# A change to a kernel

A Trainium2 kernel in raw Bass. Each change is traced through the code before it is run; then its result is given, and at the end why.

## The reference

~~~python
import numpy as np
import jax
import jax.numpy as jnp
def _softmax(x, axis=-1):
    return jax.nn.softmax(x, axis=axis)
def _gelu(x):
    return jax.nn.gelu(x, approximate=True)
def _silu(x):
    return jax.nn.silu(x)
def _sigmoid(x):
    return jax.nn.sigmoid(x)
def _layernorm(x, axis=-1, eps=1e-05):
    m = jnp.mean(x, axis=axis, keepdims=True)
    v = jnp.var(x, axis=axis, keepdims=True)
    return (x - m) / jnp.sqrt(v + eps)
def _scatter_add(tgt, idx, src, axis=0):
    return tgt.at[idx].add(src)
def _segment_sum(src, seg, n):
    return jax.ops.segment_sum(src, seg, n)
kernel_name = 'mk_seq_preln_d1_jaxref_r8_d7b363'
def setup_inputs(seed: int=0):
    np.random.seed(seed)
    _w = jnp.asarray
    def _L0_attn_setup():
        import jax, jax.numpy as jnp
        import numpy as np
        NUM_HEADS = 16
        DIM = 128
        key = jax.random.key(seed)
        kx, kwq, kbq, kwk, kbk = jax.random.split(key, 5)
        B, N, C = (2, 256, DIM)
        s = 1.0 / np.sqrt(C)
        return {'x': jax.random.normal(kx, (B, N, C), dtype=jnp.float32), 'Wq': jax.random.normal(kwq, (C, C), dtype=jnp.float32) * s, 'bq': jax.random.normal(kbq, (C,), dtype=jnp.float32) * 0.01, 'Wk': jax.random.normal(kwk, (C, C), dtype=jnp.float32) * s, 'bk': jax.random.normal(kbk, (C,), dtype=jnp.float32) * 0.01}
    _L0_attn_in = _L0_attn_setup()
    def _L0_ffn_setup():
        import jax, jax.numpy as jnp
        import numpy as np
        D_MODEL = 128
        N_EXPERTS = 8
        TOP_K = 2
        FFN_HIDDEN = 4 * D_MODEL
        key = jax.random.key(seed)
        ks = jax.random.split(key, 6)
        def xavier(k, shape):
            fan_in, fan_out = (shape[-2], shape[-1])
            lim = jnp.sqrt(6.0 / (fan_in + fan_out))
            return jax.random.uniform(k, shape, jnp.float32, -lim, lim)
        x = jax.random.normal(ks[0], (4, 256, D_MODEL), jnp.float32)
        w_gate = xavier(ks[1], (N_EXPERTS, D_MODEL))
        W1 = xavier(ks[2], (N_EXPERTS, D_MODEL, FFN_HIDDEN))
        b1 = jnp.zeros((N_EXPERTS, FFN_HIDDEN), jnp.float32)
        W2 = xavier(ks[3], (N_EXPERTS, FFN_HIDDEN, D_MODEL))
        b2 = jnp.zeros((N_EXPERTS, D_MODEL), jnp.float32)
        return {'x': x, 'w_gate': w_gate, 'W1': W1, 'b1': b1, 'W2': W2, 'b2': b2}
    _L0_ffn_in = _L0_ffn_setup()
    _d = {'L0_attn_x': _L0_attn_in['x'], 'L0_attn_Wq': _L0_attn_in['Wq'], 'L0_attn_bq': _L0_attn_in['bq'], 'L0_attn_Wk': _L0_attn_in['Wk'], 'L0_attn_bk': _L0_attn_in['bk'], 'L0_ffn_w_gate': _L0_ffn_in['w_gate'], 'L0_ffn_W1': _L0_ffn_in['W1'], 'L0_ffn_b1': _L0_ffn_in['b1'], 'L0_ffn_W2': _L0_ffn_in['W2'], 'L0_ffn_b2': _L0_ffn_in['b2']}
    _x0 = _d['L0_attn_x']
    _d['L0_attn_x'] = jax.random.normal(jax.random.fold_in(jax.random.key(seed), 1), (4, 512, 128), dtype=_x0.dtype)
    del _x0
    return _d
def reference(L0_attn_x, L0_attn_Wq, L0_attn_bq, L0_attn_Wk, L0_attn_bk, L0_ffn_w_gate, L0_ffn_W1, L0_ffn_b1, L0_ffn_W2, L0_ffn_b2):
    def _L0_attn_ref(x, Wq, bq, Wk, bk):
        import jax, jax.numpy as jnp
        import numpy as np
        NUM_HEADS = 16
        DIM = 128
        B, N, C = x.shape
        H = NUM_HEADS
        Dh = C // H
        q = (x @ Wq + bq).reshape(B, N, H, Dh).transpose(0, 2, 1, 3)
        k = (x @ Wk + bk).reshape(B, N, H, Dh).transpose(0, 2, 1, 3)
        v = k
        scale = C ** (-0.5)
        attn = jnp.einsum('bhnd,bhmd->bhnm', q, k) * scale
        attn = jax.nn.softmax(attn, axis=-1)
        out = jnp.einsum('bhnm,bhmd->bhnd', attn, v)
        return out.transpose(0, 2, 1, 3).reshape(B, N, C)
    def _L0_ffn_ref(x, w_gate, W1, b1, W2, b2):
        import jax, jax.numpy as jnp
        import numpy as np
        D_MODEL = 128
        N_EXPERTS = 8
        TOP_K = 2
        FFN_HIDDEN = 4 * D_MODEL
        B, S, D = x.shape
        flat_x = x.reshape(-1, D)
        gate = jax.nn.softmax(flat_x @ w_gate.T, axis=-1)
        topk_scores, topk_idx = jax.lax.top_k(gate, TOP_K)
        cw = (jax.nn.one_hot(topk_idx, N_EXPERTS, dtype=flat_x.dtype) * topk_scores[..., None]).sum(axis=1)
        h = jax.nn.gelu(jnp.einsum('td,edh->teh', flat_x, W1) + b1, approximate=False)
        y = jnp.einsum('teh,ehd->ted', h, W2) + b2
        out = jnp.einsum('ted,te->td', y, cw)
        return out.reshape(B, S, D)
    x = L0_attn_x
    x = x + _L0_attn_ref(_layernorm(x, axis=-1), L0_attn_Wq, L0_attn_bq, L0_attn_Wk, L0_attn_bk)
    x = x + _L0_ffn_ref(_layernorm(x, axis=-1), L0_ffn_w_gate, L0_ffn_W1, L0_ffn_b1, L0_ffn_W2, L0_ffn_b2)
    return x
_drawn_inputs = setup_inputs
def setup_inputs(seed=0):
    import zlib
    import numpy as np
    out = dict(_drawn_inputs(seed))
    spreads = {'L0_ffn_b1': (0.0, 0.1), 'L0_ffn_b2': (0.0, 0.1)}
    factors = {'L0_attn_bq': 37.686, 'L0_attn_bk': 3.684}
    for name, (base, spread) in spreads.items():
        noise = np.random.default_rng([zlib.crc32(name.encode()), seed]).standard_normal(out[name].shape)
        drawn = base * np.exp(spread * noise) if base else spread * noise
        out[name] = jnp.asarray(drawn.astype(out[name].dtype))
    for name, factor in factors.items():
        out[name] = (out[name] * factor).astype(out[name].dtype)
    return out
~~~

## The kernel

This version passes the check below. Parts that the changes do not touch are left out, as marked.

~~~python
from contextlib import ExitStack
import numpy as np
import concourse.bass as bass
from concourse import mybir
ALU = mybir.AluOpType
ACT = mybir.ActivationFunctionType
AX = mybir.AxisListType
F32 = mybir.dt.float32
F16 = mybir.dt.float16
U32 = mybir.dt.uint32
I32 = mybir.dt.int32
P = 128
WSCALE = 64.0
EPS = 1e-5
def preln_attention_moe(nc, x, wq, bq, wk, bk, w_gate, W1, b1, W2, b2, out):
    B, N, C = x.shape
    H, Dh = 16, C // 16
    E, _, F = W1.shape
    T = N // P
    G = H // 4
    HC = F // P
    NB = 23
    SLOTS_F = NB * P
    NQ = 6
    NF = B // 2
# ... lines 26 to 33 stand in the diff
        def sb(name, shape, dt):
            return ctx.enter_context(nc.sbuf_tensor(name, shape, dt))
        def psum(name, shape, dt):
            return ctx.enter_context(nc.psum_tensor(name, shape, dt))
        def sem(name):
            return ctx.enter_context(nc.semaphore(name))
        xs = [nc.dram_tensor(f"xs{f}", [SLOTS_F, 2 * ROW], F16, kind="Internal").ap() for f in range(NF)]
        yt = [nc.dram_tensor(f"yt{f}", [TOKS + SLOTS_F, C], F32, kind="Internal").ap() for f in range(NF)]
        ident = sb("ident", [P, P], F32)
        ident16 = sb("ident16", [P, P], F16)
        iota8 = sb("iota8", [P, E], F32)
# ... lines 45 to 51 stand in the diff
        wqk = sb("wqk", [P, 2 * C], F32)
# ... lines 53 to 65 stand in the diff
        ve = sb("ve", [P, 2, T], F32)
        rstd = sb("rstd", [P, 2, T], F32)
        minus = sb("minus", [P, 2, T], F32)
        shift = sb("shift", [P, 2, T], F32)
        xn = sb("xn", [P, 2, T, C], F32)
        xT = sb("xT", [P, N], F32)
        qkf = sb("qkf", [P, T, 2 * C], F32)
        q_aug = sb("q_aug", [P, 2, T, H, 32], F16)
        k_aug = sb("k_aug", [P, T, H, 32], F16)
        v_aug = sb("v_aug", [P, 2, T, H, 32], F32)
        qT0 = sb("qT0", [P, 2, G, N], F16)
        qT1 = sb("qT1", [P, 2, N], F16)
        kT = sb("kT", [P, G, N], F16)
        kTm = sb("kTm", [P, 2, G, 4, N], F16)
# ... lines 80 to 82 left out
        att = sb("att", [P, T, C], F32)
        x1 = sb("x1", [P, B, T, C], F32)
# ... lines 85 to 120 left out
        xg32 = sb("xg", [P, 8, ROW], F32)
        xg = xg32[:, :, :].bitcast(F16)
        xgT = sb("xgT", [P, 2, 4, 2, P], F16)
        grid_i = xgT[:, :, :, :, :].rearrange("p q j a n -> p (q j a n)").bitcast(I32)
        iota8i = grid_i[:, 0:E]
        thr_i = grid_i[:, E:5 * E].rearrange("p (e k) -> p e k", k=4)
# ... lines 127 to 136 stand in the diff
        AV = psum("AV", [P, N], F32)
        MISC = psum("MISC", [P, N], F32)
        MISC16 = MISC[:, :].bitcast(F16)
        SM16 = [s[:, :].bitcast(F16) for s in SM]
        ST16 = [ST[:, 1, i, :].bitcast(F16) for i in range(2)]
        UP = [ST[:, 0, i, :] for i in range(2)]
# ... lines 143 to 145 left out
        s_rows = sem("s_rows")
        s_wf = [sem("s_w1"), sem("s_w2")]
        s_bst = sem("s_bst")
        s_zero = sem("s_zero")
        s_fill = sem("s_fill")
        s_grid = sem("s_grid")
        s_wz = sem("s_wz")
# ... lines 153 to 158 stand in the diff
        x_in = [sem(f"x_in{b}") for b in range(B)]
        ln_ve = [sem("ln1_ve"), sem("ln2_ve")]
        ln_rstd = [sem("ln1_rstd"), sem("ln2_rstd")]
        ln_done = [sem("ln1_done"), sem("ln2_done")]
        misc_full = sem("misc_full")
        misc_free = sem("misc_free")
# ... lines 165 to 193 left out
        xg_in = [sem("xg_in0"), sem("xg_in1")]
        dest_done = sem("dest_done")
# ... lines 196 to 201 stand in the diff
        yg_in = [sem(f"yg_in{b}") for b in range(B)]
        res_done = sem("res_done")
        out_dma = sem("out_dma")
        dve_chain = sem("dve_chain")
# ... lines 206 to 212 stand in the diff
        W_SLOTS = (0, 1, 2, 7, 8, 9, 12, 13)
        def blocks_after(b):
            return range(NF * NB) if b == B - 1 else range(0)
        def steps(b):
            return NF * NB + LAG if b == B - 1 else 0
        def ring_sent(gq):
            return 16 * sum(group_len(k) for k in range(gq % 3, gq + 1, 3) if k // NQ == gq // NQ)
        def group_of(v):
            return NQ * (v // NB) + v % NB // 4
        def group_len(gq):
            return 4 if gq % NQ < NQ - 1 else NB - 4 * (NQ - 1)
# ... lines 224 to 248 left out
        def misc_of_step(b, i):
            todo = blocks_after(b)
# ... lines 251 to 262 left out
        misc_no = {job: n for n, job in enumerate(misc_order)}
# ... lines 264 to 274 left out
        def _(sp):
            sp.dma_start(xt[:, 0, :, :], x[0].rearrange("(t p) c -> p t c", p=P)).then_inc(x_in[0], 16)
            sp.dma_start(wqk[:, 0:C], wq).then_inc(s_w, 16)
            sp.dma_start(wqk[:, C:2 * C], wk).then_inc(s_w, 16)
# ... lines 279 to 289 stand in the diff
                else:
                    sp.wait_ge(exp_done, PAIRS * (b - 1))
                    sp.wait_ge(sm_max, SM_N * (b - 1))
                if b == 0:
                    sp.wait_ge(kT_done, n + 1)
                else:
                    sp.wait_ge(misc_free, misc_no["k", b, n] + 1)
                gs = slice(2 * n, 2 * n + 2)
                for j in range(4):
                    sp.dma_start(kTm[32 * j:32 * j + 32, b % 2, gs, j, :], kT[32 * j:32 * j + 32, gs, :]).then_inc(km_in[n], 16)
            def load_slots(gq):
                f, q = gq // NQ, gq % NQ
                sp.wait_ge(scat, 16 * 8 * 2 * (f + 1))
                if gq >= 2:
                    sp.wait_ge(misc_full, misc_no["xg", gq - 2] + 1)
                    sp.wait_ge(dest_done, gq - 1)
                js = slice(4 * q, 4 * q + group_len(gq))
                sp.dma_start(xg[:, 4 * (gq % 2):4 * (gq % 2) + group_len(gq), :],
                             xs[f].rearrange("(j p) c -> p j c", p=P)[:, js, :]).then_inc(xg_in[gq % 2], 16)
            def fetch_weights(v):
# ... lines 310 to 323 stand in the diff
                    sp.wait_ge(y_sent[f][r], ring_sent(NQ * f + 3 + r))
                rows_b = slice(2 * N * (b % 2), 2 * N * (b % 2) + 2 * N)
                sp.dma_start(yg[:, b, :, :, :], yt[f][rows_b, :].rearrange("(t p r) c -> p t r c", p=P, r=2)).then_inc(yg_in[b], 16)
            def store_out(b):
                sp.wait_ge(res_done, b + 1)
                sp.dma_start(out[b].rearrange("(t p) c -> p t c", p=P), x1[:, b, :, :]).then_inc(out_dma, 16)
# ... lines 330 to 337 stand in the diff
                    js = slice(j0, min(j0 + 8, NB))
# ... lines 339 to 344 stand in the diff
                    for n in range(2):
                        spread_k(b + 1, n)
            for gq in range(2):
                load_slots(gq)
            for v in range(RW):
                fetch_weights(v)
            for v in blocks_after(B - 1):
                if v + RW in blocks_after(B - 1):
                    fetch_weights(v + RW)
# ... lines 354 to 366 left out
            sp.wait_ge(out_dma, 16 * B)
        @block.gpsimd
        def _(pool):
            chain = [0]
            def link(ins):
                chain[0] += 1
                ins.then_inc(pool_chain, 1)
                pool.wait_ge(pool_chain, chain[0])
# ... lines 375 to 383 left out
            def add_out(b, g):
                pool.wait_ge(misc_free, misc_no["out", b, g] + 1)
                cols_g = slice(32 * g, 32 * g + 32)
                pool.tensor_tensor(x1[:, b, :, cols_g], xt[:, b % 3, :, cols_g], att[:, :, cols_g], ALU.add).then_inc(x1_done, 1)
            link(pool.memset(ident[:, :], 0.0))
            pool.memset(neg_half[:, :], -0.5).then_inc(s_const, 1)
            pool.affine_select(out=ident[:, :], in_=ident[:, :], compare_op=ALU.not_equal, fill=1.0,
                               base=0, pattern=[[-1, P]], channel_multiplier=1).then_inc(s_const, 1)
            pool.wait_ge(s_const, 2)
            pool.tensor_copy(ident16[:, :], ident[:, :]).then_inc(s_const, 1)
# ... lines 394 to 398 left out
            pool.iota(iota8i[:, :], pattern=[[1, E]], base=0, channel_multiplier=0)
            pool.iota(thr_i[:, :, :], pattern=[[0, E], [P, 4]], base=0, channel_multiplier=0)
# ... lines 401 to 418 stand in the diff
            pool.memset(kTm[:, 1, :, :, :], 0.0).then_inc(s_kTm, 1)
            def lo_part(b, n):
                pool.wait_ge(aug_hi, 5 * b + 2 * n + 1)
                qb = q_aug[:, b % 2, :, :, :]
                dst, hi, c0 = [(k_aug[:, :, :, 16:24], k_aug[:, :, :, 0:8], C), (qb[:, :, :, 8:16], qb[:, :, :, 0:8], 0)][n]
                pool.tensor_tensor(dst, qkf[:, :, c0:c0 + C].rearrange("p t (h d) -> p t h d", d=Dh), hi,
                                   ALU.subtract).then_inc(aug_lo, 1)
            def rest_w1(i):
# ... lines 427 to 439 stand in the diff
            def scatter(b, k):
                r, t = k % 2, k // 2
# ... lines 442 to 446 left out
                pool.indirect_dma_start(out=xs[b // 2], out_offset=bass.IndirectOffsetOnAxis(ap=pos[:, b, r, t:t + 1], axis=0),
                                        in_=x2s[:, t, :], in_offset=None,
                                        bounds_check=SLOTS_F - 1).then_inc(scat, 16)
            def send_results(gq):
                f, q = gq // NQ, gq % NQ
                pool.wait_ge(yev_done, gq + 1)
                pool.wait_ge(dest_done, gq + 1)
                for j in range(group_len(gq)):
                    pool.indirect_dma_start(out=yt[f], out_offset=bass.IndirectOffsetOnAxis(ap=dest[:, f, 4 * q + j:4 * q + j + 1], axis=0),
                                            in_=ysb[:, gq % 3, j, :], in_offset=None,
# ... lines 457 to 473 left out
            for b in range(1, B):
# ... lines 475 to 483 left out
                if b == 1:
                    inv_sqrt(3, 0)
# ... lines 486 to 491 stand in the diff
            scatter_all(3)
            for gq in range(NF * NQ):
                send_results(gq)
        @block.scalar
        def _(act):
            qv = qkf[:, :, 0:C].rearrange("p t (h d) -> p t h d", d=Dh)
            kv = qkf[:, :, C:2 * C].rearrange("p t (h d) -> p t h d", d=Dh)
            def hi_part(b, n):
                if b == 0:
                    act.wait_ge(qk_done, 2)
                else:
                    act.wait_ge(misc_free, misc_no["pr", b, 1] + 1)
# ... lines 504 to 508 left out
                dst, src = [(k_aug[:, :, :, 0:8], kv), (k_aug[:, :, :, 8:16], kv), (qb[:, :, :, 0:8], qv),
                            (qb[:, :, :, 16:24], qv), (vb[:, :, :, 0:8], kv)][n]
                act.activation(dst, src, ACT.Copy).then_inc(aug_hi, 1)
            def first_kT(n):
                act.wait_ge(kT_full, n + 1)
                act.activation(kT[:, 2 * n:2 * n + 2, :].rearrange("p g n -> p (g n)"), SM16[n],
                               ACT.Copy).then_inc(kT_done, 1)
            def take_kT(b, n):
                act.wait_ge(misc_full, misc_no["k", b, n] + 1)
                act.wait_ge(km_in[n], 64 * b)
                act.activation(kT[:, 2 * n:2 * n + 2, :].rearrange("p g n -> p (g n)"), MISC16,
                               ACT.Copy).then_inc(misc_free, 1)
            def take_xT(b):
                act.wait_ge(misc_full, misc_no["x", b] + 1)
                act.activation(xT[:, :], MISC[:, :], ACT.Copy).then_inc(misc_free, 1)
            def take_qT(b, n):
                act.wait_ge(misc_full, misc_no["q", b, n] + 1)
                act.activation(qT0[:, b % 2, 2 * n:2 * n + 2, :].rearrange("p g n -> p (g n)"), MISC16,
                               ACT.Copy).then_inc(misc_free, 1)
            def ln_apply(b, ln):
# ... lines 529 to 533 left out
                for t in range(T):
                    act.activation(xn[:, ln, t, :], src[:, t, :], ACT.Identity, scale=rstd[:, ln, t:t + 1],
                                   bias=shift[:, ln, t:t + 1]).then_inc(ln_done[ln], 1)
            def take_qr(b, g):
                act.wait_ge(misc_full, misc_no["qr", b, g] + 1)
                act.activation(qT1[:, g % 2, :], MISC16[:, 0:N], ACT.Copy).then_inc(misc_free, 1)
            for n in range(4):
                hi_part(0, n)
            for n in range(2):
# ... lines 543 to 567 stand in the diff
            def take_x2(b):
                act.wait_ge(misc_full, misc_no["x2", b] + 1)
                act.activation(x2f[:, :], MISC[:, :], ACT.Copy).then_inc(misc_free, 1)
# ... lines 571 to 573 left out
                act.activation(x2s[:, :, 0:C], xn[:, 1, :, :], ACT.Copy).then_inc(x2hi_done, 1)
            def take_logits(b):
                act.wait_ge(misc_full, misc_no["lg", b] + 1)
                if b >= 1:
                    act.wait_ge(chosen_done, b)
                act.activation(lgs[:, :, :].rearrange("p t e -> p (t e)"), MISC[:, 0:T * E], ACT.Copy).then_inc(misc_free, 1)
            def take_ranks(b):
                act.wait_ge(misc_full, misc_no["rk", b] + 1)
                if b >= 1:
                    act.wait_ge(pos_done, b)
                act.activation(ranks[:, :], MISC[:, 64:136], ACT.Copy).then_inc(misc_free, 1)
            def split_w1(e):
                act.wait_ge(s_wf[0], 16)
# ... lines 587 to 609 stand in the diff
                if job[0] == "q":
                    take_qT(job[1], job[2])
                if job[0] == "k":
# ... lines 613 to 620 stand in the diff
                    take_logits(job[1])
                if job[0] == "rk":
                    take_ranks(job[1])
            def take_av(gg):
                act.wait_ge(av_step, 4 * (gg + 1))
                act.activation(avs[:, gg % 2, :], AV[:, :], ACT.Copy).then_inc(av_done, 1)
            def weights(b, s, pr):
# ... lines 628 to 631 left out
                act.activation(probs[:, n % 4, :, :], ST[:, n % 2, :, :], ACT.Exp, scale=SCALE).then_inc(exp_done, 1)
            for b in range(B):
                todo = blocks_after(b)
                for s in slots(b):
# ... lines 636 to 648 left out
                        ln_apply(b - 1, 1)
                    if b == 0 and s in W_SLOTS:
# ... lines 651 to 658 stand in the diff
                        take_av(G * b + s // 4 - 1)
                for i in range(steps(b)):
                    for v in todo[i:i + 1]:
# ... lines 662 to 668 left out
                    for v in todo[i - LAG - 1:i - LAG] if i > LAG else []:
                        if v + 1 == group_first(group_of(v)) + group_len(group_of(v)):
                            take_y(group_of(v))
                for v in todo[steps(b) - LAG - 1:] if b else []:
                    if v + 1 == group_first(group_of(v)) + group_len(group_of(v)):
                        take_y(group_of(v))
        @block.vector
        def _(dve):
            chain = [0]
            def link(ins):
                chain[0] += 1
                ins.then_inc(dve_chain, 1)
                dve.wait_ge(dve_chain, chain[0])
# ... lines 682 to 691 left out
            def first_apply():
                dve.wait_ge(ln_rstd[0], 1)
                for t in range(T):
                    dve.tensor_scalar(xn[:, 0, t, :], xt[:, 0, t, :], mv[:, 0, t, 0:1], rstd[:, 0, t:t + 1],
                                      ALU.subtract, ALU.mult).then_inc(ln_done[0], 1)
            def first_add_bias(n):
                dve.wait_ge(qk_full, n + 1)
                dve.tensor_tensor(qkf[:, 2 * n:2 * n + 2, :], SM[n][:, :].rearrange("p (t c) -> p t c", t=2),
                                  bqk[:, :].unsqueeze(1).broadcast_to([P, 2, 2 * C]), ALU.add).then_inc(qk_done, 1)
            def add_bias(b, n):
                dve.wait_ge(misc_full, misc_no["pr", b, n] + 1)
                dve.wait_ge(aug_hi, 5 * b)
                dve.wait_ge(aug_lo, 2 * b)
                dve.tensor_tensor(qkf[:, 2 * n:2 * n + 2, :], MISC[:, :].rearrange("p (t c) -> p t c", t=2),
                                  bqk[:, :].unsqueeze(1).broadcast_to([P, 2, 2 * C]), ALU.add).then_inc(misc_free, 1)
            def first_lo_part(n):
                dve.wait_ge(aug_hi, 2 * n + 1)
                qb = q_aug[:, 0, :, :, :]
                dst, hi, c0 = [(k_aug[:, :, :, 16:24], k_aug[:, :, :, 0:8], C), (qb[:, :, :, 8:16], qb[:, :, :, 0:8], 0)][n]
                dve.tensor_tensor(dst, qkf[:, :, c0:c0 + C].rearrange("p t (h d) -> p t h d", d=Dh), hi,
                                  ALU.subtract).then_inc(aug_lo, 1)
# ... lines 713 to 727 left out
            def take_out(b, g):
                dve.wait_ge(misc_full, misc_no["out", b, g] + 1)
                ot = MISC[:, :].rearrange("p (t j r) -> p t j r", t=T, r=32)
                link(dve.reciprocal(rden[:, g % 2, :, :], ot[:, :, :, 8]))
                cols_g = slice(32 * g, 32 * g + 32)
                dve.tensor_tensor(att[:, :, cols_g].rearrange("p t (j d) -> p t j d", d=Dh),
# ... lines 734 to 739 stand in the diff
                dve.wait_ge(misc_free, misc_no["lg", b] + 1)
                for t in range(T):
# ... lines 742 to 751 left out
            def choose(b):
                for r in range(2):
                    last = dve.tensor_tensor(pickd[:, r, :, :], iota8[:, :].unsqueeze(1).broadcast_to([P, T, E]),
# ... lines 755 to 759 left out
                dve.tensor_tensor(lsh[:, :, :], top[:, :, :], per_tile(top[:, :, 0], E), ALU.subtract).then_inc(lg_shift, 1)
# ... lines 761 to 763 left out
            def count_new(b):
                dve.wait_ge(misc_free, misc_no["rk", b] + 1)
# ... lines 766 to 815 left out
            def name_rows(gq):
# ... lines 817 to 819 left out
                link(dve.tensor_tensor(same[:, f, js], xg32[:, ring, C + 1], exp_f[:, f, js], ALU.is_equal))
                link(dve.tensor_tensor(same[:, f, js], xg32[:, ring, C], same[:, f, js], ALU.subtract))
# ... lines 822 to 838 left out
            def empty_misc(job):
                if job[0] == "pr":
# ... lines 841 to 846 stand in the diff
            def second_stats(b):
                dve.wait_ge(x1_done, G * (b + 1))
# ... lines 849 to 908 left out
            for b in range(B):
                todo = blocks_after(b)
# ... lines 911 to 927 left out
                        for gq in range(2):
                            name_rows(gq)
# ... lines 930 to 935 stand in the diff
                    if i == 3:
                        top_values(b)
# ... lines 938 to 950 left out
                    for v in todo[i:i + 1]:
                        gq = group_of(v)
                        if v == group_first(gq) + 3 - (group_len(gq) == 3) and gq + 2 < NF * NQ:
# ... lines 954 to 960 left out
        def _(pe):
# ... lines 962 to 985 left out
            def score_max(b, m):
# ... lines 987 to 990 left out
                if b >= 1 and m % 32 == 0:
                    pe.wait_ge(misc_free, misc_no["q", b, m // 32] + 1)
# ... lines 993 to 1015 left out
            def score_pair(b, s, pr):
# ... lines 1017 to 1020 left out
                if c == 0:
                    pe.wait_ge(misc_free, misc_no["qr", b, g] + 1)
# ... lines 1023 to 1048 left out
            def turn_x2(b):
                for t in range(T):
                    pe.wait_ge(ln_done[1], T * b + t + 1)
                    last = pe.transpose(MISC[:, P * t:P * t + P], xn[:, 1, t, :], ident[:, :])
                return last
            def logits(b):
                pe.wait_ge(misc_free, misc_no["x2", b] + 1)
                for t in range(T):
                    last = pe.matmul(MISC[:, E * t:E * t + E], x2f[:, P * t:P * t + P], cols[:, :], start=True, stop=True)
                return last
            expert = {}
            def pick_expert(v):
# ... lines 1061 to 1063 left out
                expert[v] = pe.value_load(exp_i[0:1, f, j:j + 1], min_val=0, max_val=E - 1)
            def up(v):
                gq, j = group_of(v), v % NB % 4
                pe.wait_ge(w_in[v % RW], 16 * (v // RW + 1))
                if j == 0:
                    pe.wait_ge(misc_free, misc_no["xg", gq] + 1)
# ... lines 1070 to 1079 stand in the diff
                last.then_inc(up_full, 1)
# ... lines 1081 to 1097 stand in the diff
                flat = chosen[:, :, :].rearrange("p t e -> p (t e)")
                pe.matmul(MISC[:, 64:64 + T * E], tri[:, :], flat, start=True, stop=False)
                for d in range(1, T):
                    pe.matmul(MISC[:, 64 + E * d:64 + E * T], ones[:, :], flat[:, 0:E * (T - d)], start=False, stop=(d == T - 1))
                for t in range(T):
                    last = pe.matmul(MISC[:, 128:128 + E], ones[:, :], chosen[:, t, :], start=(t == 0), stop=(t == T - 1))
                return last
            def fill_misc(job):
                pe.wait_ge(misc_free, misc_no[job])
                if job[0] == "x":
                    last = turn_x(job[1], MISC)
                if job[0] == "pr":
                    pe.wait_ge(misc_free, misc_no["x", job[1]] + 1)
                    project(2 * job[2], MISC)
                    last = project(2 * job[2] + 1, MISC)
                if job[0] == "k":
                    last = turn_k(job[1], job[2], MISC16)
                if job[0] == "q":
                    last = turn_q(job[1], job[2], MISC16)
# ... lines 1117 to 1120 left out
                if job[0] == "xg":
# ... lines 1122 to 1128 left out
                last.then_inc(misc_full, 1)
# ... lines 1130 to 1138 left out
                project(2 * n + 1, SM[n]).then_inc(qk_full, 1)
            for n in range(2):
# ... lines 1141 to 1148 stand in the diff
            for b in range(B):
                for s in slots(b):
# ... lines 1151 to 1170 left out
                todo = blocks_after(b)
# ... lines 1172 to 1198 left out
~~~

## The check

Each version is built for the chip and then run in the instruction-level simulator with its race detector on. The run must end, and the outputs must be finite and agree with the reference within bounds. A version can fail by a data race, a semaphore race, a deadlock, NaN or inf, wrong values, a read of memory that it has not written, or a refusal by the build. The simulator fills memory that was never written with NaN and refuses most reads of bytes that still belong to an earlier tile. The race detector takes semaphore waits and drains, with what follows from them, as order. Queue order serves between TensorE's matmuls and transposes, except in the row-tile case below; on another engine it does not order a compute instruction's write after an earlier compute instruction's read, whatever the distance. It also counts as data races, when nothing orders them, two engines on one PSUM bank and 32-partition quadrant, reads included; two matmuls from different row tiles of one tiling mode into one bank and quadrant; and two Pool instructions in which different Q7 cores both read or both write the same 16 partitions, the cores being counted from each operand's start partition. A wait on an engine's compute instruction covers its earlier compute instructions. Most reads of SBUF or PSUM bytes last written under another tensor's name are refused, padding included.

## Change 1, to the kernel above

~~~diff
--- before.py
+++ after.py
@@ -26,8 +26,7 @@
     ROW = C + 2
     TOKS = 2 * N * 2
     RW = 6
-    WB = 2 * F + P
-    HR = 3
+    WB = 2 * F + 2 * HC
     SCALE = float(C) ** -0.5
     assert C == P and Dh == 8 and N == 512
     with ExitStack() as ctx:
@@ -45,7 +44,6 @@
         neg_half = sb("neg_half", [P, T], F32)
         tri = sb("tri", [P, P], F16)
         ones = sb("ones", [P, P], F16)
-        sel = sb("sel", [P, HC, P], F16)
         two = sb("two", [P, P], F16)
         thr = sb("thr", [P, E, 4], F32)
         blk = sb("blk", [P, NB, E], F32)
@@ -53,13 +51,15 @@
         bqk = sb("bqk", [P, 2 * C], F32)
         cols = sb("cols", [P, E], F32)
         w1 = sb("w1", [P, E, F], F32)
-        w2 = sb("w2", [P, E, F], F32)
+        w2pk = sb("w2pk", [P, E, 2 * F], F16)
         wpk = sb("wpk", [P, E, WB], F16)
+        wpk32 = wpk[:, :, :].bitcast(F32)
         b2p = sb("b2p", [P, E, P], F16)
         wblk = sb("wblk", [P, RW, WB], F16)
+        wblk32 = wblk[:, :, :].bitcast(F32)
         wblk_flat = wblk[:, :, :].rearrange("p r w -> p (r w)")
-        bst = wblk_flat[0:36, 0:4 * E * P].bitcast(F32).rearrange("p (n e h) -> p n e h", n=2, e=E)
-        bst16 = wblk_flat[0:36, 4 * E * P:6 * E * P].rearrange("p (n e h) -> p n e h", n=2, e=E)
+        bst = wblk_flat[0:36, 0:2 * E * P].bitcast(F32).rearrange("p (e h) -> p e h", e=E)
+        bst16 = wblk_flat[0:36, 2 * E * P:3 * E * P].rearrange("p (e h) -> p e h", e=E)
         xt = sb("xt", [P, 3, T, C], F32)
         stats = sb("stats", [P, 2, T, 6], F32)
         mv = sb("mv", [P, 2, T, 2], F32)
@@ -127,10 +127,12 @@
         blk_i = grid_i[:, 5 * E:5 * E + NB * E].rearrange("p (j e) -> p j e", e=E)
         spare_i = grid_i[:, 5 * E + NB * E:5 * E + NB * E + NB]
         dest_i = grid_i[:, 480:480 + T]
-        rows = grid_i[0:E, 512:512 + P].bitcast(F32)
+        rows = grid_i[0:E + E * HC, 512:512 + P].bitcast(F32)
         w1_flat = w1[:, :, :].rearrange("p e h -> p (e h)")
-        hf = w1_flat[:, 0:HR * F].rearrange("p (r h) -> p r h", r=HR)
-        ysb = w1_flat[:, HR * F:(HR + 3) * F].rearrange("p (q j c) -> p q j c", q=3, c=C)
+        hf = w1_flat[:, 0:2 * F].rearrange("p (r h) -> p r h", r=2)
+        hh = w1_flat[:, 2 * F:2 * F + 3 * F // 2].bitcast(F16).rearrange("p (r h) -> p r h", r=3)
+        hl = w1_flat[:, 2 * F + 3 * F // 2:5 * F].bitcast(F16).rearrange("p (r h) -> p r h", r=3)
+        ysb = w1_flat[:, 5 * F:8 * F].rearrange("p (q j c) -> p q j c", q=3, c=C)
         yg = probs[:, :, :, :].rearrange("p a i n -> p (a i n)").rearrange("p (b t r c) -> p b t r c", b=B, t=T, r=2)
         SM = [psum(f"SM{i}", [P, N], F32) for i in range(2)]
         ST = psum("ST", [P, 2, 2, N], F32)
@@ -153,6 +155,10 @@
         s_wfs = sem("s_wfs")
         s_wh = sem("s_wh")
         s_wl = sem("s_wl")
+        s_vfs = sem("s_vfs")
+        s_vh = sem("s_vh")
+        s_vl = sem("s_vl")
+        s_bfs = sem("s_bfs")
         s_b16 = sem("s_b16")
         s_bh = sem("s_bh")
         s_bl = sem("s_bl")
@@ -196,6 +202,7 @@
         w_in = [sem(f"w_in{i}") for i in range(RW)]
         up_full = sem("up_full")
         gelu_done = sem("gelu_done")
+        split_done = sem("split_done")
         down_done = sem("down_done")
         yev_done = sem("yev_done")
         y_sent = [[sem(f"y_sent{f}{r}") for r in range(3)] for f in range(NF)]
@@ -206,7 +213,7 @@
         pool_chain = sem("pool_chain")
         SM_N = 4 * H
         PAIRS = G * 4 * 2
-        LAG = 1
+        LAG = 2
         LEAD = 16
         QR = [-1, 3, 7, 11]
         WARM = 9
@@ -279,11 +286,10 @@
             sp.dma_start(bqk[:, 0:C], bq.partition_broadcast(P)).then_inc(s_w, 16)
             sp.dma_start(bqk[:, C:2 * C], bk.partition_broadcast(P)).then_inc(s_w, 16)
             sp.dma_start(w1[:, :, :], W1.rearrange("e d h -> d e h")).then_inc(s_wf[0], 16)
-            sp.dma_start(rows[:, :], w_gate).then_inc(s_rows, 16)
+            sp.dma_start(rows[0:E, :], w_gate).then_inc(s_rows, 16)
+            sp.dma_start(rows[E:E + E * HC, :], b1.rearrange("e (c h) -> (e c) h", h=P)).then_inc(s_rows, 16)
             for b in (1, 2):
                 sp.dma_start(xt[:, b, :, :], x[b].rearrange("(t p) c -> p t c", p=P)).then_inc(x_in[b], 16)
-            sp.dma_start(w2[:, :, :].rearrange("p e (c d) -> p e c d", c=HC),
-                         W2.rearrange("e (c p) d -> p e c d", p=P)).then_inc(s_wf[1], 16)
             def spread_k(b, n):
                 if b <= 1:
                     sp.wait_ge(s_kTm, b + 1)
@@ -310,14 +316,14 @@
                 f, j = v // NB, v % NB
                 if v == 0:
                     sp.wait_ge(s_wl, E)
-                    sp.wait_ge(s_bl, 2)
-                    sp.wait_ge(s_bh, 2)
+                    sp.wait_ge(s_bl, 1)
+                    sp.wait_ge(s_bh, 1)
                 if j == 0:
                     sp.wait_ge(ex_done, f + 1)
                 if v >= RW:
-                    sp.wait_ge(up_full, v - RW + 1)
+                    sp.wait_ge(gelu_done, v - RW + 1)
                 e = sp.value_load(exp_i[0:1, f, j:j + 1], min_val=0, max_val=E - 1)
-                sp.dma_start(wblk[:, v % RW, :], wpk[:, bass.ds(e, 1), :].rearrange("p a w -> p (a w)")).then_inc(w_in[v % RW], 16)
+                sp.dma_start(wblk32[:, v % RW, :], wpk32[:, bass.ds(e, 1), :].rearrange("p a w -> p (a w)")).then_inc(w_in[v % RW], 16)
             def load_results(b):
                 f = b // 2
                 for r in range(3):
@@ -330,8 +336,7 @@
             for n in range(2):
                 spread_k(0, n)
             for r0 in (0, 32):
-                sp.dma_start(bst[r0:r0 + HC, 0, :, :], b1.rearrange("e (c h) -> c e h", h=P)).then_inc(s_bst, 16)
-                sp.dma_start(bst[r0:r0 + 1, 1, :, :], b2.unsqueeze(0)).then_inc(s_bst, 16)
+                sp.dma_start(bst[r0:r0 + 1, :, :], b2.unsqueeze(0)).then_inc(s_bst, 16)
             sp.wait_ge(s_zero, 1)
             for f in range(NF):
                 for j0 in range(0, NB, 8):
@@ -339,6 +344,9 @@
                     sp.dma_start(xs[f].rearrange("(j p) c -> p j c", p=P)[:, js, :], xg[:, 0:js.stop - j0, :]).then_inc(s_fill, 16)
             for b in range(B):
                 if b == 1:
+                    sp.wait_ge(s_wl, E)
+                    sp.dma_start(w1[:, :, :].rearrange("p e (c d) -> p e c d", c=HC),
+                                 W2.rearrange("e (c p) d -> p e c d", p=P)).then_inc(s_wf[1], 16)
                     sp.wait_ge(x1_done, G)
                     sp.dma_start(xt[:, 0, :, :], x[3].rearrange("(t p) c -> p t c", p=P)).then_inc(x_in[3], 16)
                 if b < B - 1:
@@ -401,18 +409,14 @@
             pool.iota(spare_i[:, :], pattern=[[P, NB]], base=TOKS, channel_multiplier=1)
             pool.iota(dest_i[:, :], pattern=[[2 * P, T]], base=1, channel_multiplier=2)
             pool.iota(blk_i[:, :, :], pattern=[[1, NB], [0, E]], base=0, channel_multiplier=0).then_inc(s_grid, 1)
-            pool.memset(wpk[:, :, 2 * F:WB], 0.0).then_inc(s_wz, 1)
             pool.memset(b2p[:, :, :], 0.0).then_inc(s_wz, 1)
             pool.memset(ones[:, :], 1.0)
             pool.memset(tri[:, :], 1.0)
-            pool.memset(sel[:, :, :], 0.0)
             link(pool.memset(two[:, :], 0.0))
             pool.affine_select(out=tri[:, :], in_=tri[:, :], compare_op=ALU.is_gt, fill=0.0,
                                base=0, pattern=[[1, P]], channel_multiplier=-1)
             for r0 in (0, 32):
-                pool.affine_select(out=sel[:, :, :], in_=sel[:, :, :], compare_op=ALU.not_equal, fill=1.0,
-                                   base=-r0, pattern=[[-1, HC], [0, P]], channel_multiplier=1)
-                link(pool.affine_select(out=two[:, :], in_=two[:, :], compare_op=ALU.not_equal, fill=1.0 / WSCALE,
+                link(pool.affine_select(out=two[:, :], in_=two[:, :], compare_op=ALU.not_equal, fill=1.0,
                                         base=-r0, pattern=[[0, P]], channel_multiplier=1))
             link(pool.memset(xg32[:, :, :], 0.0))
             pool.memset(xg32[:, :, C:C + 1], float(8 * TOKS)).then_inc(s_zero, 1)
@@ -427,13 +431,13 @@
                 pool.wait_ge(s_wh, i + 1)
                 pool.tensor_tensor(wpk[:, i, F:2 * F], w1[:, i, :], wpk[:, i, 0:F], ALU.subtract).then_inc(s_wl, 1)
             def rest_bias():
-                pool.wait_ge(s_b16, 2)
-                pool.wait_ge(s_wl, E)
+                pool.wait_ge(s_b16, 1)
                 pool.wait_ge(x2lo_done, 1)
-                pool.tensor_tensor(wpk[32:32 + HC, :, 2 * F:WB], bst[32:32 + HC, 0, :, :],
-                                   bst16[32:32 + HC, 0, :, :], ALU.subtract).then_inc(s_bl, 1)
-                pool.tensor_tensor(b2p[32:33, :, :], bst[32:33, 1, :, :], bst16[32:33, 1, :, :], ALU.subtract).then_inc(s_bl, 1)
-                pool.wait_ge(s_bl, 2)
+                pool.tensor_tensor(b2p[32:33, :, :], bst[32:33, :, :], bst16[32:33, :, :], ALU.subtract).then_inc(s_bl, 1)
+                pool.wait_ge(s_bl, 1)
+            def rest_w2(i):
+                pool.wait_ge(s_vh, i + 1)
+                pool.tensor_tensor(w2pk[:, i, F:2 * F], w1[:, i, :], w2pk[:, i, 0:F], ALU.subtract).then_inc(s_vl, 1)
             def rest_x2(b):
                 pool.wait_ge(x2hi_done, b + 1)
                 pool.tensor_tensor(x2s[:, :, C:2 * C], xn[:, 1, :, :], x2s[:, :, 0:C], ALU.subtract).then_inc(x2lo_done, 1)
@@ -486,6 +490,9 @@
                 scatter_all(b - 1)
                 for g in range(3):
                     add_out(b, g)
+                if b in (1, 2):
+                    for e in range(4 * (b - 1), 4 * b):
+                        rest_w2(e)
             add_out(3, 3)
             inv_sqrt(3, 1)
             rest_x2(3)
@@ -543,25 +550,28 @@
                 first_kT(n)
             hi_part(0, 4)
             act.wait_ge(misc_full, misc_no["rows",] + 1)
-            act.activation(cols[:, :], MISC[:, 0:E], ACT.Copy).then_inc(misc_free, 1)
+            act.activation(cols[:, :], MISC[:, 0:E], ACT.Copy)
+            act.activation(wpk32[:, :, F:F + HC], MISC[:, E:E + E * HC].rearrange("p (e c) -> p e c", c=HC),
+                           ACT.Copy).then_inc(misc_free, 1)
             take_qr(0, 0)
-            def take_xg(gq):
-                act.wait_ge(misc_full, misc_no["xg", gq] + 1)
-                n = group_len(gq)
-                act.activation(xgT[:, gq % 2, 0:n, :, :].rearrange("p j a n -> p (j a n)"), MISC16[:, 0:2 * P * n],
-                               ACT.Copy).then_inc(misc_free, 1)
             def gelu(v):
+                if v == 0:
+                    act.wait_ge(s_vl, E)
                 act.wait_ge(up_full, v + 1)
-                if v >= HR:
-                    act.wait_ge(down_done, v - HR + 1)
-                act.activation(hf[:, v % HR, :], UP[v % 2], ACT.Gelu, scale=1.0 / WSCALE).then_inc(gelu_done, 1)
+                if v >= 2:
+                    act.wait_ge(split_done, v - 1)
+                for c in range(HC):
+                    cs = slice(P * c, P * c + P)
+                    last = act.activation(hf[:, v % 2, cs], UP[v % 2][:, cs], ACT.Gelu, scale=1.0 / WSCALE,
+                                          bias=wblk32[:, v % RW, F + c:F + c + 1])
+                last.then_inc(gelu_done, 1)
             def take_y(gq):
                 act.wait_ge(down_done, group_first(gq) + group_len(gq))
                 if gq >= 3:
                     act.wait_ge(y_sent[(gq - 3) // NQ][gq % 3], ring_sent(gq - 3))
                 n = group_len(gq)
                 act.activation(ysb[:, gq % 3, 0:n, :].rearrange("p j c -> p (j c)"), Y[gq % 2][:, 0:P * n],
-                               ACT.Copy).then_inc(yev_done, 1)
+                               ACT.Copy, scale=1.0 / WSCALE).then_inc(yev_done, 1)
             def gate_exp(b):
                 act.wait_ge(lg_shift, b + 1)
                 act.activation(gexp[:, :, :], lsh[:, :, :], ACT.Exp).then_inc(gexp_done, 1)
@@ -587,23 +597,21 @@
                 act.activation(w1[:, e, :], w1[:, e, :], ACT.Copy, scale=WSCALE).then_inc(s_wfs, 1)
                 act.wait_ge(s_wfs, e + 1)
                 act.activation(wpk[:, e, 0:F], w1[:, e, :], ACT.Copy).then_inc(s_wh, 1)
+            def split_w2(e):
+                act.wait_ge(s_wf[1], 16)
+                act.activation(w1[:, e, :], w1[:, e, :], ACT.Copy, scale=WSCALE).then_inc(s_vfs, 1)
+                act.wait_ge(s_vfs, e + 1)
+                act.activation(w2pk[:, e, 0:F], w1[:, e, :], ACT.Copy).then_inc(s_vh, 1)
             def split_bias(k):
-                b1_32, b2_32 = slice(32, 32 + HC), slice(32, 33)
                 if k == 0:
-                    act.wait_ge(s_bst, 64)
-                    act.wait_ge(s_wz, 2)
-                    act.activation(bst[b1_32, 0, :, :], bst[b1_32, 0, :, :], ACT.Copy, scale=WSCALE).then_inc(s_wfs, 1)
+                    act.wait_ge(s_bst, 32)
+                    act.wait_ge(s_wz, 1)
+                    act.activation(bst[32:33, :, :], bst[32:33, :, :], ACT.Copy, scale=WSCALE).then_inc(s_bfs, 1)
                 if k == 1:
-                    act.activation(bst[b2_32, 1, :, :], bst[b2_32, 1, :, :], ACT.Copy, scale=WSCALE).then_inc(s_wfs, 1)
+                    act.wait_ge(s_bfs, 1)
+                    act.activation(bst16[32:33, :, :], bst[32:33, :, :], ACT.Copy).then_inc(s_b16, 1)
                 if k == 2:
-                    act.wait_ge(s_wfs, E + 2)
-                    act.activation(bst16[b1_32, 0, :, :], bst[b1_32, 0, :, :], ACT.Copy).then_inc(s_b16, 1)
-                if k == 3:
-                    act.activation(bst16[b2_32, 1, :, :], bst[b2_32, 1, :, :], ACT.Copy).then_inc(s_b16, 1)
-                if k == 4:
-                    act.activation(wpk[0:HC, :, 2 * F:WB], bst[0:HC, 0, :, :], ACT.Copy, scale=WSCALE).then_inc(s_bh, 1)
-                if k == 5:
-                    act.activation(b2p[0:1, :, :], bst[0:1, 1, :, :], ACT.Copy, scale=WSCALE).then_inc(s_bh, 1)
+                    act.activation(b2p[0:1, :, :], bst[0:1, :, :], ACT.Copy, scale=WSCALE).then_inc(s_bh, 1)
             def empty_misc(job):
                 if job[0] == "x":
                     take_xT(job[1])
@@ -613,8 +621,6 @@
                     take_kT(job[1], job[2])
                 if job[0] == "qr":
                     take_qr(job[1], job[2])
-                if job[0] == "xg":
-                    take_xg(job[1])
                 if job[0] == "x2":
                     take_x2(job[1])
                 if job[0] == "lg":
@@ -651,8 +657,10 @@
                         split_w1(W_SLOTS.index(s))
                     if b == 0 and s >= 14:
                         split_bias(s - 14)
-                    if b == 1 and s in (0, 1, 2, 4):
-                        split_bias((0, 1, 2, 4).index(s) + 2)
+                    if b == 1 and s == 0:
+                        split_bias(2)
+                    if b in (1, 2) and s >= 12:
+                        split_w2(4 * (b - 1) + s - 12)
                     if b >= 1 and s == 11:
                         gate_exp(b - 1)
                     if s % 4 == 0 and G * b + s // 4 >= 1:
@@ -734,6 +742,17 @@
                                   ot[:, :, :, 0:8],
                                   rden[:, g % 2, :, :].unsqueeze(3).broadcast_to([P, T, 4, Dh]),
                                   ALU.mult).then_inc(misc_free, 1)
+            def take_xg(gq):
+                dve.wait_ge(misc_full, misc_no["xg", gq] + 1)
+                n = group_len(gq)
+                dve.tensor_copy(xgT[:, gq % 2, 0:n, :, :].rearrange("p j a n -> p (j a n)"),
+                                MISC16[:, 0:2 * P * n]).then_inc(misc_free, 1)
+            def split_hidden(v):
+                dve.wait_ge(gelu_done, v + 1)
+                if v >= 3:
+                    dve.wait_ge(down_done, v - 2)
+                link(dve.tensor_copy(hh[:, v % 3, :], hf[:, v % 2, :]))
+                dve.tensor_tensor(hl[:, v % 3, :], hf[:, v % 2, :], hh[:, v % 3, :], ALU.subtract).then_inc(split_done, 1)
             def per_tile(a, n):
                 return a.unsqueeze(2).broadcast_to([P, T, n])
             def top_values(b):
@@ -841,6 +860,8 @@
                     add_bias(job[1], job[2])
                 if job[0] == "out":
                     take_out(job[1], job[2])
+                if job[0] == "xg":
+                    take_xg(job[1])
             def first_stats(b):
                 dve.wait_ge(x_in[b], 16)
                 ln_stats(0, xt[:, b % 3, :, :])
@@ -930,6 +951,8 @@
                 for i in range(steps(b)):
                     for job in misc_of_step(b, i):
                         empty_misc(job)
+                    for v in todo[i:i + 1]:
+                        split_hidden(v)
                     if i == 0:
                         second_stats(b)
                         ln_aggregate(1)
@@ -1070,10 +1093,9 @@
                 if v >= 2:
                     pe.wait_ge(gelu_done, v - 1)
                 dst, wb = UP[v % 2], wblk[:, v % RW, :]
-                pe.matmul(dst, wb[:, 2 * F:WB], sel[:, :, :].rearrange("p c n -> p (c n)"), start=True, stop=False)
                 for c in range(HC):
                     col = dst[:, P * c:P * c + P]
-                    pe.matmul(col, wb[:, P * c:P * c + P], xgT[:, gq % 2, j, 0, :], start=False, stop=False)
+                    pe.matmul(col, wb[:, P * c:P * c + P], xgT[:, gq % 2, j, 0, :], start=(c == 0), stop=False)
                     pe.matmul(col, wb[:, P * c:P * c + P], xgT[:, gq % 2, j, 1, :], start=False, stop=False)
                     last = pe.matmul(col, wb[:, F + P * c:F + P * c + P], xgT[:, gq % 2, j, 0, :],
                                      start=False, stop=(c == HC - 1))
@@ -1081,17 +1103,19 @@
             def down(v):
                 gq, j = group_of(v), v % NB % 4
                 if v == 0:
-                    pe.wait_ge(s_wf[1], 16)
+                    pe.wait_ge(s_vl, E)
                 if j == 0 and gq >= 2:
                     pe.wait_ge(yev_done, gq - 1)
                 dst = Y[gq % 2][:, P * j:P * j + P]
                 pe.matmul(dst, two[:, :], b2p[:, bass.ds(expert[v], 1), :].rearrange("p a n -> p (a n)"),
                           start=True, stop=False)
-                pe.wait_ge(gelu_done, v + 1)
+                pe.wait_ge(split_done, v + 1)
+                wv = w2pk[:, bass.ds(expert[v], 1), :].rearrange("p a n -> p (a n)")
                 for c in range(HC):
-                    last = pe.matmul(dst, hf[:, v % HR, P * c:P * c + P],
-                                     w2[:, bass.ds(expert[v], 1), P * c:P * c + P].rearrange("p a n -> p (a n)"),
-                                     start=False, stop=(c == HC - 1))
+                    hi, lo = slice(P * c, P * c + P), slice(F + P * c, F + P * c + P)
+                    pe.matmul(dst, hh[:, v % 3, hi], wv[:, hi], start=False, stop=False)
+                    pe.matmul(dst, hh[:, v % 3, hi], wv[:, lo], start=False, stop=False)
+                    last = pe.matmul(dst, hl[:, v % 3, hi], wv[:, hi], start=False, stop=(c == HC - 1))
                 last.then_inc(down_done, 1)
             def rank_tokens(b):
                 pe.wait_ge(chosen_done, b + 1)
@@ -1141,8 +1165,8 @@
                 turn_k(0, n, SM16[n]).then_inc(kT_full, 1)
             for n in range(2):
                 turn_q(0, n, ST16[n]).then_inc(qT_full, 1)
-            pe.wait_ge(s_rows, 16)
-            pe.transpose(MISC[:, 0:E], rows[:, :], ident[0:E, 0:E]).then_inc(misc_full, 1)
+            pe.wait_ge(s_rows, 32)
+            pe.transpose(MISC[:, 0:E + E * HC], rows[:, :], ident[0:E + E * HC, 0:E + E * HC]).then_inc(misc_full, 1)
             for m in range(0, LEAD, 2):
                 first_score_max(m)
             fill_misc(("qr", 0, 0))
~~~

### Trace

1. Inventory, in diff order.
- `WB` goes from 1152 to `2F+2HC` = 1032; `HR` and `sel` go.
- `w2` becomes `w2pk` (fp16 hi and lo). `wpk32`/`wblk32` are fp32 views; `bst`/`bst16` keep only b2.
- `rows` grows to 40 partitions. `w1_flat` is recut into `hf`(2), `hh`(3), `hl`(3), `ysb`.
- New semaphores: `s_vfs`, `s_vh`, `s_vl`, `s_bfs`, `split_done`. `LAG` becomes 2.
- SP: b1 joins `rows`; W2 is loaded into `w1` at b==1; `fetch_weights` waits on `gelu_done`.
- Pool: `two` is filled with 1.0, one `s_wz` increment goes, `rest_w2` is new.
- ACT: b1 columns go to `wpk32`, Gelu takes a bias, `split_w2` is new, `take_y` scales, and `take_xg` leaves.
- DVE gains `take_xg` and `split_hidden`.
- PE: `up` loses the `sel` matmul, `down` takes three fp16 products, and the rows transpose is 40 wide.

2. Sizes. `w1_flat` has 4096 words: `hf` 0:1024, `hh` 1024:1792 (1536 halves, 3x512), `hl` 1792:2560, `ysb` 2560:4096 (3*4*128 = 1536). Nothing overlaps. `w2pk` is 16384 bytes per partition, as `w2` was. `wpk`, `wblk` and `sel` shrink or vanish, so space falls. One `wblk` row is 2064 bytes, a multiple of 4. `bst` takes halves 0:2048 and `bst16` 2048:3072 of 6192.

3. b1 path. Do `rows` partitions 8..39 collide with the iotas? Those use `grid_i` columns up to 247 and 480:484, against 512:640 here. Two DMAs add 32 and PE waits `s_rows, 32`. The transpose puts b1[e, 128c+p] at MISC[p, 8+4e+c]. ACT writes it to `wpk32[p, e, 512+c]`, which is half 1024 = 2F onward. All 516 words of each fetched row are therefore written. Gelu uses `F + c` as a per-partition bias; `up` puts hidden units on partitions, so the bias lies on the right axis. It is unscaled, and `scale=1.0/WSCALE` acts only on the input.

4. Reads of `wpk` by SP at v=0. `s_wl >= E` covers the Pool lo and, through `s_wh`, the ACT hi. The b1 copy is an earlier ACT instruction than the one raising `s_bh`, whose wait covers it. That DMA overwrites `bst`; Pool's reader is covered by `s_bl, 1`, and ACT's by `s_bh, 1`.

5. b2. DMAs fill partitions 0 and 32; `s_bst, 32` is the full count. k=0 scales partition 32 in place, k=1 waits `s_bfs, 1` and rounds, k=2 writes b2p[0]. Pool writes b2p[32] after `s_b16, 1`. The b2p memset is ordered by `s_wz, 1`, now the only increment. Slots 14 and 15 at b=0 and slot 0 at b=1 give k=0,1,2. `two` rows 0 and 32 are 1.0, so Y holds 64*b2, matching 64*h*W2; `take_y` divides both by 64.

6. Reuse of `w1` for W2. Could the DMA land while W1 is still read? `sp.wait_ge(s_wl, E)` precedes it; Pool's last read raises the eighth `s_wl`, and every ACT hi read precedes through `s_wh`. `split_w2` waits `s_wf[1], 16`, scales, waits `s_vfs`, rounds; Pool subtracts after `s_vh`. Slots 12..15 at b=1 give e=0..3, at b=2 e=4..7, so `s_vl` reaches 8.

7. Does `rest_w2` stall Pool into a cycle? At b=1 it holds Pool until ACT passes slot 15. Pool's later work is the next iteration. A cycle would need ACT at b=1, slots 12..15, to depend on Pool work placed in iteration 2. Lines 475 to 483 and ACT's 636 to 648 are left out. What is printed shows `inv_sqrt(3, 0)` inside iteration 1 before `rest_w2`, so batch preparation runs ahead. No cycle is visible, but the question stays partly open.

8. `hf`/`hh`/`hl` rings. gelu(0) waits `s_vl, 8`, so W2 in `w1` is dead before `hf` is written. gelu(2) waits `split_done, 1`, i.e. split(0) has read hf[0]. split(3) waits `down_done, 1`, so down(0) is finished with hh[0]. split(45) waits 43, down(42) done, same slot 0. The fp16 copy is linked before the subtraction reads it. down(v) waits `split_done, v+1`.

9. PSUM in `up`. Only c=0 has `start=True`. The PSUM page of the Trainium skill says the clear covers the whole 2 KiB bank on the written quadrants, and a later matmul without the flag overwrites where the bit is clear. UP[i] is one bank of 512 fp32, and c=1..3 use disjoint columns: first product overwrites, later ones add. Bits stay consistent.

10. `wblk` now has a second reader, ACT's bias. Fetch v waits `gelu_done, v-5`: for v=6, value 1, gelu(0) done. `last.then_inc` covers the four pieces, and `up_full` behind it covers PE's reads.

11. Moving `take_xg` off ACT removes an ACT-to-PE order: `misc_free` of xg 0 once implied that ACT's last Exp had left ST. Does up(0) now race on ST[:,0,0]? No wait on `exp_done` is printed in `up`. However, attention-value matmuls read `probs` and need every Exp, and the out job needs `av_done`; PE is in order behind both if batch 3's slots and out job come first. PE's slot loop stands before `todo`. The AV lines are left out, but their inputs require that wait. This also covers down(0)'s first matmul, which precedes the `split_done` wait.

12. `take_xg` on DVE: PSUM to SBUF in fp16 is legal, and MISC uses stay serialized by `fill_misc`. Writing xgT over old xgT is covered by `misc_full`, which follows ups of group gq-2 on PE. DVE's own early reads of `grid_i` need order too: the same `misc_full` wait had to order ACT's write after them.

13. Step coupling. At DVE step 0, `split_hidden(0)` comes before `second_stats(3)`. Would ACT need those statistics before gelu(0)? ACT's step opens with `for v in todo[i:i+1]`; its body and the place of `ln_apply` are left out. gelu(0) itself needs only up(0) and `s_vl`. Printed waits point backwards: gelu(i) needs split(i-2), split(i) needs down(i-3), down(i-3) is PE step i-1. `up(i)` needs gelu(i-2). No loop.

14. Tail. `steps` = 46+2 = 48; down reaches 45 at i=47. `take_y` in the loop covers v up to 44, and the tail slice begins at 48-2-1 = 45, the last block. `take_y(gq)` waits on ring gq-3, and `down` waits `yev_done, gq-1`; unchanged.

15. Numerics. hi*hi + hi*lo + lo*hi leaves an error near 2^-22, and 64*W2 is about 6 at most, inside fp16.

16. Weighing. No printed line gives a race, an unwritten read or a wrong scale. The riskiest new access is ACT's `hf` over W2 in `w1`, closed by `act.wait_ge(s_vl, E)`. The residual risk is a stall from Pool's `rest_w2` or DVE's `split_hidden` against left-out lines, then the lost ACT order on ST. The forecast is a pass.

Verdict before the run: it passes the check (chance of passing: 75 in 100).

### Result

The version passed the check.

## Why change 1 passed

A near version produced NaN or inf:

~~~text
NonfiniteError: wpk has 21 nan elements, 0.015897529069767442%
~~~

From that version to this one:

~~~diff
--- before.py
+++ after.py
@@ -324,5 +324,5 @@
                     sp.wait_ge(gelu_done, v - RW + 1)
                 e = sp.value_load(exp_i[0:1, f, j:j + 1], min_val=0, max_val=E - 1)
-                sp.dma_start(wblk[:, v % RW, :], wpk[:, bass.ds(e, 1), :].rearrange("p a w -> p (a w)")).then_inc(w_in[v % RW], 16)
+                sp.dma_start(wblk32[:, v % RW, :], wpk32[:, bass.ds(e, 1), :].rearrange("p a w -> p (a w)")).then_inc(w_in[v % RW], 16)
             def load_results(b):
                 f = b // 2
~~~

The easiest break is the per-block weight fetch. Change 1 stores b1 as fp32 behind the fp16 weights, in halves 1024 to 1031 of each `wpk` row. ACT writes them through `wpk32[:, :, F:F + HC]`. The near version fetched the row as `wpk[:, bass.ds(e, 1), :]`, an fp16 view.

Half of each fp32 number is mantissa bits. Read as fp16, such a half is NaN or inf whenever its five exponent bits are all ones. The message fits: 21 at 0.015897529069767442% makes 132096 elements, which is 128 × 1032, one expert's row. It holds 512 such low halves, and 1 in 32 is about 16. That these halves are the 21 is likely; the message gives no positions.

The line that keeps it right is `sp.dma_start(wblk32[:, v % RW, :], wpk32[:, bass.ds(e, 1), :]...)`. The bias words are then true fp32 numbers. A weight pair read as fp32 has all eight exponent bits set only if its upper fp16 is itself inf or NaN, so finite weights pass.

The deciding rule, that the simulator checks a DMA's source for finiteness in the dtype of its view, is read from the message together with the one line that differs. Both views move the same 2064 bytes per partition, so the near version should deliver the same bytes on a chip (not run).

The trace in hindsight. The forecast was right, but the trace never asked whether the mixed row is finite in the dtype in which SP reads it. Step 3 came nearest: it showed that "All 516 words of each fetched row are therefore written", with b1 at half 1024, yet tested only coverage. Steps 4 and 10 checked the same fetch for order. Step 16 named `hf` over W2 as the riskiest access instead.

Steps 7, 11 and 13 leaned on left-out lines, and step 12 closed the early `grid_i` reads on what the old wait "had to order". The pass settles, for the simulator, the doubts about a stall from `rest_w2` or `split_hidden` and about the lost ACT order on ST.

To carry over. When a change packs fp32 words into an fp16 tensor, check the dtype of every view that reads the mixed row, a plain DMA copy included: fp32 mantissa halves can read as fp16 NaN, while finite fp16 pairs never read as fp32 NaN.
